# A change to a kernel

A Trainium2 kernel in raw Bass. Each change is traced through the code before it is run; then its result is given, and at the end why.

## The inputs

The reference program's inputs, by name, type and shape:

~~~text
x: float32 [128, 64, 128]
ctx_1024: float32 [128, 64, 128]
L0_xattn_Wk_w: float32 [128, 128]
L0_xattn_Wk_b: float32 [128]
L0_xattn_Wq_w: float32 [128, 128]
L0_xattn_Wq_b: float32 [128]
L0_xattn_Wv_w: float32 [128, 128]
L0_xattn_Wv_b: float32 [128]
L0_xattn_Wo_w: float32 [128, 128]
L0_xattn_Wo_b: float32 [128]
L0_ffn_qweights: int32 [6, 128, 128]
L0_ffn_scales: float32 [6, 128, 8]
L0_ffn_biases: float32 [6, 128]
L0_ffn_lora_a: float32 [6, 32, 128]
L0_ffn_lora_b: float32 [6, 128, 32]
L0_ffn_ln_gamma: float32 [3, 128]
L0_ffn_ln_beta: float32 [3, 128]
~~~

## The kernel

This version passes the check below. Parts that the changes do not touch are left out, as marked.

~~~python
from contextlib import ExitStack
import concourse.bass as bass
from concourse import mybir
F32 = mybir.dt.float32
F16 = mybir.dt.float16
BF16 = mybir.dt.bfloat16
I32 = mybir.dt.int32
ALU = mybir.AluOpType
ACT = mybir.ActivationFunctionType
AX_X = mybir.AxisListType.X
BATCH, SEQ, D = 128, 64, 128
HEADS = 16
DH = D // HEADS
TOKENS = BATCH * SEQ
P = 128
TILE = P
CHUNK = 512
TPC = CHUNK // TILE
NCHUNK = TOKENS // CHUNK
PPC = CHUNK // (2 * SEQ)
GROUPS = 4
SLOTS = HEADS // GROUPS
ROWS_PER_SLOT = DH * 2 * 2
GROUP = 16
NSC = D // GROUP
RANK = 32
NLIN = 6
NBLK = 3
EPS = 1e-5
SCALE = 1.0 / (DH ** 0.5)
STACK_DMAS = SLOTS + 2
ROW_BQ, ROW_BK, ROW_BV, ROW_BO = 0, 1, 2, 3
ROW_BL = 4
ROW_GAMMA = ROW_BL + NLIN
ROW_BETA = ROW_GAMMA + NBLK
NROWS = ROW_BETA + NBLK
BIAS_ROWS = [ROW_BV, ROW_BO, ROW_BL, ROW_BL + 2, ROW_BL + 4]
STAGES = 8
EARLY = {13: (0,), 14: (1, 2), 16: (3, 4)}
FIRST_STEP = 5
def build(nc, x, ctx_in, wk, bk, wq, bq, wv, bv, wo, bo, qw, qs, qb, la, lb, gamma, beta, out):
# ... lines 42 to 45 left out
    q_dram = nc.dram_tensor("q_parts", [NCHUNK, P, 2, 2 * CHUNK], F16, kind="Internal").ap()
    k_dram = nc.dram_tensor("k_parts", [NCHUNK, P, 2, CHUNK], F16, kind="Internal").ap()
    with ExitStack() as es:
        def sb(name, shape, dt=F32):
            return es.enter_context(nc.sbuf_tensor(name, shape, dt))
        def ps(name, shape, dt=F32):
            return es.enter_context(nc.psum_tensor(name, shape, dt))
        def sem(name):
            return es.enter_context(nc.semaphore(name))
        ident = sb("ident", [P, P])
# ... lines 56 to 63 left out
        la_in = [sb("la_in0", [P, P]), sb("la_in1", [2 * RANK, P])]
# ... lines 65 to 77 left out
        w_deq = sb("w_deq", [P, NLIN, P])
        w_eff = sb("w_eff", [P, NLIN, P])
        lb_t = [sb("lb_t0", [P, P]), sb("lb_t1", [2 * RANK, P])]
        lin_t = sb("lin_t", [P, NLIN, P])
        x_all = sb("x_all", [P, NCHUNK, TPC, D])
# ... lines 83 to 87 left out
        rstd = sb("rstd", [P, TPC])
        nmr = sb("nmr", [P, TPC])
        xln = sb("xln", [P, TPC, D])
# ... lines 91 to 115 left out
        bank = [score_ps[0][:, 0:CHUNK], score_ps[0][:, CHUNK:], score_ps[1][:, 0:CHUNK], score_ps[1][:, CHUNK:],
                att_ps[:, :], wo_ps[:, :], work0[:, :], work1[:, :]]
# ... lines 118 to 124 left out
        s_split = sem("s_split")
        s_tr = sem("s_tr")
        s_wready = sem("s_wready")
        s_pick = sem("s_pick")
        s_deq = sem("s_deq")
        s_lbt_ps = sem("s_lbt_ps")
        s_lbt = sem("s_lbt")
        s_lora = sem("s_lora")
        s_weff = sem("s_weff")
        s_lint_ps = sem("s_lint_ps")
        s_lint = sem("s_lint")
# ... lines 136 to 142 left out
        s_nmr = sem("s_nmr")
        s_xln = sem("s_xln")
        s_xln_ps = sem("s_xln_ps")
# ... lines 146 to 178 left out
        def live(c):
            return not isinstance(c, int) or 0 <= c < NCHUNK
        def some(count):
            return not isinstance(count, int) or count > 0
        def query0(pair, b):
            return 256 * (pair // 2) + SEQ * (pair % 2) + TILE * b
        def chunks(eng, body, step):
            for c in range(-3, 2):
                body(c, c % 2, c // 2)
            with eng.Fori(1, 6) as i:
                body(2 * i, 0, i)
                body(2 * i + 1, 1, i)
            for c in range(12, NCHUNK + 2):
                body(c, c % 2, c // 2)
                for t in EARLY.get(c, ()):
                    step(t, t % 2)
        def steps(eng, body):
            for t in range(FIRST_STEP, 8):
                body(t, t % 2)
            with eng.Fori(4, 8) as i:
                body(2 * i, 0)
                body(2 * i + 1, 1)
            for t in range(16, NCHUNK + STAGES - 1):
                body(t, t % 2)
        def first_layer_bank(v, t):
            return bank[6] if isinstance(t, int) and t == 2 else bank[3 - v]
        def transpose_bank(v, t):
            return bank[3] if isinstance(t, int) and t < FIRST_STEP else (None, bank[5], bank[4], bank[3])[v]
        def second_layer_bank(v, t):
            return bank[6] if isinstance(t, int) and t < FIRST_STEP else (None, bank[4], bank[3], bank[6])[v]
        block = es.enter_context(nc.Block())
        @block.sync
        def _(sp):
            sp.dma_start(x_all[:, 0, :, :], x_t[0]).then_inc(s_xin[0], 16)
            for k, src in (("q", wq), ("k", wk)):
                sp.dma_start(w_in[k][:, :], src).then_inc(s_qk_load, 16)
            sp.dma_start(ctx_sb[0][:, :, :], ctx_t[0]).then_inc(s_ctxin[0], 16)
            for r, src in ((ROW_BQ, bq), (ROW_BK, bk), (ROW_BV, bv), (ROW_BO, bo)):
                sp.dma_start(rows[r:r + 1, :], src.rearrange("(a n) -> a n", a=1)).then_inc(s_row_load, 16)
            sp.dma_start(rows[ROW_BL:ROW_BL + NLIN, :], qb).then_inc(s_row_load, 16)
            sp.dma_start(rows[ROW_GAMMA:ROW_GAMMA + NBLK, :], gamma).then_inc(s_row_load, 16)
            sp.dma_start(rows[ROW_BETA:ROW_BETA + NBLK, :], beta).then_inc(s_row_load, 16)
            sp.dma_start(x_all[:, 1, :, :], x_t[1]).then_inc(s_xin[1], 16)
            for k, src in (("v", wv), ("o", wo)):
                sp.dma_start(w_in[k][:, :], src).then_inc(s_vo_load, 16)
            def chunk(c, par, half):
                if isinstance(c, int) and c == -2:
                    sp.dma_start(x_all[:, 2:4, :, :], x_pt[:, 2:4, :, :]).then_inc(s_xin[2], 16)
                    sp.dma_start(qw_in[:, :, :], qw.rearrange("l o d -> o l d")).then_inc(s_fload, 16)
                    sp.dma_start(qs_in[:, :, :], qs.rearrange("l o s -> o l s")).then_inc(s_fload, 16)
                    la_rows = la.rearrange("l r d -> (l r) d")
                    sp.dma_start(la_in[0][:, :], la_rows[0:P, :]).then_inc(s_fload, 16)
                    sp.dma_start(la_in[1][:, :], la_rows[P:, :]).then_inc(s_fload, 16)
                    sp.dma_start(lb_in[:, :, :], lb.rearrange("l o r -> o l r")).then_inc(s_fload, 16)
                if live(c + 2):
                    sp.wait_ge(s_q_lo, c + 3)
                    sp.dma_start(q_dram[c + 2], parts[par][:, 0, :, :].rearrange("f l t -> f (l t)").unsqueeze(1)
                                 .broadcast_to([P, 2, 2 * CHUNK])).then_inc(s_q_out, 16)
                if live(c + 4):
                    if live(c + 2):
                        sp.wait_ge(s_ctx_ps, c + 3)
                    sp.dma_start(ctx_sb[par][:, :, :], ctx_t[c + 4]).then_inc(s_ctxin[par], 16)
                    if not isinstance(c, int) or c >= 0:
                        sp.dma_start(x_all[:, c + 4, :, :], x_t[c + 4]).then_inc(s_xnext[par], 16)
                if live(c + 2):
                    if live(c):
                        sp.wait_ge(s_scores, PPC * (c + 1))
                    sp.wait_ge(s_k_lo, c + 3)
                    sp.dma_start(k_dram[c + 2], parts[par][:, 1, :, :]).then_inc(s_k_out, 16)
                    if isinstance(c, int) and c < 0:
                        sp.wait_ge(s_const, c + 8)
                    sp.wait_ge(s_q_out, 16 * (c + 3))
                    src = q_dram[c + 2].rearrange("(g s j) a (l t) -> s (j a l) g t", g=GROUPS, s=SLOTS, l=2)
                    for s in range(SLOTS):
                        r = ROWS_PER_SLOT * s
                        sp.dma_start(q_stack[par][r:r + ROWS_PER_SLOT, :, s, :], src[s]).then_inc(s_stack[par], 16)
                    sp.wait_ge(s_k_out, 16 * (c + 3))
                    src = k_dram[c + 2].rearrange("(g r) l t -> (r l) g t", g=GROUPS)
                    for a in range(2):
                        sp.dma_start(k_stack[par][a:P:2, :, :], src).then_inc(s_stack[par], 16)
            def step(t, par):
                k = t - 7
                if live(k):
                    sp.wait_ge(p_out, k + 1)
                    sp.dma_start(out_t[k], x_all[:, k, :, :]).then_inc(s_store, 16)
            chunks(sp, chunk, step)
            steps(sp, step)
            sp.wait_ge(s_store, 16 * NCHUNK)
        @block.gpsimd
        def _(pool):
            nc.gpsimd.memset(ident[:, :], 0.0).then_inc(s_const, 1)
            pool.wait_ge(s_const, 1)
            nc.gpsimd.affine_select(out=ident[:, :], in_=ident[:, :], compare_op=ALU.not_equal, fill=1.0, base=0,
# ... lines 272 to 274 left out
            def chunk(c, par, half):
                if isinstance(c, int) and c == -2:
                    nc.gpsimd.memset(bias3[:, :], 0.0).then_inc(s_const, 1)
                    nc.gpsimd.memset(wo_split[:, :, :, :], 0.0).then_inc(s_const, 1)
                    nc.gpsimd.memset(q_stack[0][:, :, :, :].bitcast(F32), 0.0).then_inc(s_const, 1)
                if isinstance(c, int) and c == -1:
                    nc.gpsimd.memset(q_stack[1][:, :, :, :].bitcast(F32), 0.0).then_inc(s_const, 1)
                    for i in range(2):
                        nc.gpsimd.memset(v_diag[i][:, :], 0.0).then_inc(s_const, 1)
                for p in range(PPC):
                    n = PPC * c + p
                    mc = c - (p == 0)
                    if live(mc):
                        m = n - 1
                        pool.wait_ge(s_rz, m + 1)
                        e = probs[(p - 1) % 4]
                        nc.gpsimd.tensor_tensor(e[:, :, :], e[:, :, :],
                                                rz[(p - 1) % 4][:, :].unsqueeze(1).broadcast_to([P, HEADS, SEQ]),
                                                ALU.mult).then_inc(s_probs, 1)
                    if p == 1 and live(c + 3):
                        pool.wait_ge(s_stats, c + 4)
                        if some(c + 3):
                            pool.wait_ge(s_xln, c + 3)
                        nc.gpsimd.tensor_tensor(rstd[:, :], veps[:, :], minus_half[:, 0:TPC], ALU.pow).then_inc(s_rstd, 1)
                        pool.wait_ge(s_rstd, c + 4)
                        nc.gpsimd.tensor_tensor(nmr[:, :], negmean[:, :], rstd[:, :], ALU.mult).then_inc(s_nmr, 1)
            def norm_scales(b, lo, hi, count):
                pool.wait_ge(p_st[b], count)
                nc.gpsimd.tensor_tensor(rs2[b][:, lo:hi], ve2[b][:, lo:hi], minus_half[:, lo:hi],
                                        ALU.pow).then_inc(p_rs[b], 1)
                pool.wait_ge(p_rs[b], count)
                nc.gpsimd.tensor_tensor(nmr2[b][:, lo:hi], nm2[b][:, lo:hi], rs2[b][:, lo:hi],
                                        ALU.mult).then_inc(p_nmr[b], 1)
            def step(t, par):
# ... lines 309 to 318 left out
                if live(t):
# ... lines 320 to 326 left out
                    nc.gpsimd.tensor_tensor(z[0][par][:, :, :], z[0][par][:, :, :],
                                            nmr2[0][:, 0:TPC].unsqueeze(2).broadcast_to([P, TPC, D]),
                                            ALU.add).then_inc(p_z[0], 1)
            chunks(pool, chunk, step)
            steps(pool, step)
        @block.vector
        def _(dve):
            dve.wait_ge(s_const, 2)
            nc.vector.tensor_copy(ident_bf[:, :], ident[:, :]).then_inc(s_cast, 1)
            nc.vector.tensor_scalar(neg_ident[:, :], ident[:, :], -1.0, None, ALU.mult).then_inc(s_cast, 1)
            def small_weights():
                nc.vector.tensor_tensor(pick_a[:, :], ident[:, 0:NROWS], ident[:, 32:32 + NROWS], ALU.add).then_inc(s_pick, 1)
                dve.wait_ge(s_pick, 1)
                nc.vector.tensor_tensor(pick[:, :], pick_a[:, :], ident[:, 64:64 + NROWS], ALU.add).then_inc(s_pick, 1)
                dve.wait_ge(s_pick, 2)
                for i, r in enumerate(BIAS_ROWS):
                    nc.vector.tensor_copy(pick_row[:, i, :], pick[:, r:r + 1].broadcast_to([P, P])).then_inc(s_pick, 1)
                dve.wait_ge(s_row_load, 16 * 7)
                nc.vector.tensor_copy(rows_h[:, :].rearrange("p (h j) -> p h j", j=DH),
                                      rows[:, :].rearrange("p (j h) -> p h j", j=DH)).then_inc(s_wperm, 1)
                dve.wait_ge(s_const, 5)
                nc.vector.tensor_copy(bias3[0:NROWS, :], rows[:, :]).then_inc(s_split, 1)
                dve.wait_ge(s_split, 1)
                nc.vector.tensor_tensor(row_r1[:, :], rows[:, :], bias3[0:NROWS, :], ALU.subtract).then_inc(s_split, 1)
                dve.wait_ge(s_split, 2)
                nc.vector.tensor_copy(bias3[32:32 + NROWS, :], row_r1[:, :]).then_inc(s_split, 1)
                nc.vector.tensor_copy(row_mid[:, :], row_r1[:, :]).then_inc(s_split, 1)
                dve.wait_ge(s_split, 4)
                nc.vector.tensor_tensor(row_r2[:, :], row_r1[:, :], row_mid[:, :],
                                        ALU.subtract).then_inc(s_split, 1)
                dve.wait_ge(s_split, 5)
                nc.vector.tensor_copy(bias3[64:64 + NROWS, :], row_r2[:, :]).then_inc(s_split, 1)
                dve.wait_ge(s_vo_load, 16 * 2)
                wo_cols = w_in["o"][:, :].rearrange("p (j o u) -> p o u j", o=2, u=8)
                for o in range(2):
                    for b in range(2):
                        dst = wo_split[:, o, b, :].rearrange("p (u b j) -> p b u j", u=8, b=2)
                        nc.vector.tensor_copy(dst[:, b], wo_cols[:, o]).then_inc(s_wperm, 1)
            def feed_forward_weights():
                dve.wait_ge(s_fload, 16 * 5)
                nc.vector.tensor_scalar(w_deq[:, :, :], qw_in[:, :, :], 1.0 / 7.5, -1.0, ALU.mult,
                                        ALU.add).then_inc(s_deq, 1)
                dve.wait_ge(s_deq, 1)
                nc.vector.tensor_tensor(
                    w_deq[:, :, :].rearrange("p l (s e) -> p (l s) e", e=GROUP),
                    w_deq[:, :, :].rearrange("p l (s e) -> p (l s) e", e=GROUP),
                    qs_in[:, :, :].rearrange("p l s -> p (l s)").unsqueeze(2).broadcast_to([P, NLIN * NSC, GROUP]),
                    ALU.mult).then_inc(s_deq, 1)
                dve.wait_ge(s_lbt_ps, 2)
                nc.vector.tensor_copy(lb_t[0][:, :], bank[4][:, 0:P]).then_inc(s_lbt, 1)
                nc.vector.tensor_copy(lb_t[1][:, :], bank[5][0:2 * RANK, 0:P]).then_inc(s_lbt, 1)
                dve.wait_ge(s_deq, 2)
                for i in range(NLIN):
                    dve.wait_ge(s_lora, i + 1)
                    nc.vector.tensor_tensor(w_eff[:, i, :], bank[i % 4][:, 0:P] if i < 4 else bank[i][:, 0:P],
                                            w_deq[:, i, :], ALU.add).then_inc(s_weff, 1)
            def combine(k, bn_done, step_done, used, done, st, ag, ve, nm):
                dve.wait_ge(bn_done, k + 1)
                nc.vector.tensor_tensor(ag[:, 0, :], st[:, :, 1], st[:, :, 4], ALU.add)
                nc.vector.scalar_tensor_tensor(ag[:, 1, :], st[:, :, 2], EPS * D, st[:, :, 5], ALU.add, ALU.add)
                nc.vector.tensor_tensor(ag[:, 2, :], st[:, :, 1], st[:, :, 4], ALU.subtract).then_inc(step_done, 1)
                dve.wait_ge(step_done, 2 * k + 1)
                nc.vector.scalar_tensor_tensor(ag[:, 3, :], ag[:, 2, :], 0.25, ag[:, 2, :], ALU.mult,
                                               ALU.mult).then_inc(step_done, 1)
                dve.wait_ge(step_done, 2 * k + 2)
                if some(k):
                    dve.wait_ge(used, k)
                nc.vector.tensor_scalar(nm[:, :], ag[:, 0, :], -0.5, None, ALU.mult)
                nc.vector.scalar_tensor_tensor(ve[:, :], ag[:, 1, :], 1.0 / D, ag[:, 3, :], ALU.mult,
                                               ALU.add).then_inc(done, 1)
            def chunk(c, par, half):
                if isinstance(c, int) and c == -2:
                    small_weights()
                for p in range(PPC):
                    n = PPC * c + p
                    if isinstance(c, int) and c == -1 and p == 3:
                        feed_forward_weights()
                    if live(c):
                        dve.wait_ge(s_scores, n + 1)
                        if some(n - 1):
                            dve.wait_ge(s_shifted, n - 1)
                        nc.vector.tensor_reduce(negmax[p % 2][:, :],
                                                score_ps[p % 2][:, :].rearrange("p (h k) -> p k h", k=SEQ),
                                                AX_X, ALU.max, negate=True).then_inc(s_negmax, 1)
                    if p == 1 and live(c + 3):
                        if isinstance(c, int) and c + 3 < 3:
                            dve.wait_ge(s_xin[c + 3], 16)
                        elif not isinstance(c, int) or c + 3 >= 4:
                            dve.wait_ge(s_xnext[1 - par], 16 * (half + par))
                        for t in range(TPC):
                            ins = nc.vector.bn_stats(stats[:, t, :], x_all[:, c + 3, t, :])
                        ins.then_inc(s_bn, 1)
                        combine(c + 3, s_bn, s_aggr, s_nmr, s_stats, stats, agg, veps, negmean)
                    mc = c - (p == 0)
                    if live(mc):
                        m = n - 1
                        q = (p - 1) % 2
                        dve.wait_ge(s_exp, m + 1)
                        nc.vector.tensor_reduce(zsum[q][:, :], probs[(p - 1) % 4][:, :, :].rearrange("p h k -> p k h"),
                                                AX_X, ALU.add).then_inc(s_zsum, 1)
                        dve.wait_ge(s_zsum, m + 1)
                        if some(m - 3):
                            dve.wait_ge(s_probs, m - 3)
                        nc.vector.reciprocal(rz[(p - 1) % 4][:, :], zsum[q][:, :]).then_inc(s_rz, 1)
                    if p == 3 and live(c - 2):
                        dve.wait_ge(s_wo, c - 1)
                        nc.vector.tensor_tensor(x_all[:, c - 2, :, :],
                                                wo_ps[:, :].rearrange("p (t d) -> p t d", t=TPC),
                                                x_all[:, c - 2, :, :], ALU.add).then_inc(s_x2, 1)
            def batch_stats(b, lo, hi, count):
                combine(count - 1, p_bn[b], p_mv[b], p_nmr[b], p_st[b], st2[b][:, lo:hi, :], ag2[b][:, :, lo:hi],
                        ve2[b][:, lo:hi], nm2[b][:, lo:hi])
            def step(t, par):
                if isinstance(t, int) and t <= FIRST_STEP:
                    dve.wait_ge(s_x2, t + 1 if t < FIRST_STEP else NCHUNK)
                if live(t):
                    for i in range(TPC):
# ... lines 444 to 459 left out
                if live(t - 4) or live(t - 2):
                    ins.then_inc(p_bn[1], 1)
                    batch_stats(1, 0 if live(t - 4) else TPC, 2 * TPC if live(t - 2) else TPC, t - 1)
                for v, k in ((3, t - 7), (2, t - 5), (1, t - 3)):
                    if live(k):
                        q = (par - 2 * v - 1) % 2
                        dve.wait_ge(p_c[v], k + 1)
                        if v == 3:
                            if some(k):
                                dve.wait_ge(p_ht, k)
                        elif some(k - 1):
                            dve.wait_ge(p_h[v + 1], k - 1)
                        nc.vector.scalar_tensor_tensor(h[v][0 if v == 3 else q][:, :], second_layer_bank(v, t),
                                                       cols[:, ROW_BL + 2 * v - 1:ROW_BL + 2 * v],
                                                       h[v - 1][q][:, :], ALU.add, ALU.add).then_inc(p_h[v], 1)
                if live(t - 7):
                    k = t - 7
                    dve.wait_ge(p_ht, k + 1)
                    nc.vector.tensor_tensor(x_all[:, k, :, :], bank[5].rearrange("p (t d) -> p t d", t=TPC),
                                            x_all[:, k, :, :], ALU.add).then_inc(p_out, 1)
            chunks(dve, chunk, step)
            steps(dve, step)
        @block.scalar
        def _(act):
            def transposed(i):
                act.wait_ge(s_tr, (1, 2, 4)[i])
                nc.scalar.activation(w_t["qkv"[i]][:, :].rearrange("p (h j) -> p h j", j=DH),
                                     bank[i][:, 0:P].rearrange("p (j h) -> p h j", j=DH), ACT.Copy).then_inc(s_wready, 1)
            transposed(0)
            transposed(1)
            def feed_forward_weights():
                for i in range(NLIN):
                    act.wait_ge(s_lint_ps, i + 1)
                    nc.scalar.activation(lin_t[:, i, :], bank[i][:, 0:P] if i < 4 else bank[i % 4][:, P:2 * P],
                                         ACT.Copy).then_inc(s_lint, 1)
            def chunk(c, par, half):
                if isinstance(c, int) and c == -2:
                    act.wait_ge(s_tr, 3)
                    nc.scalar.activation(cols[:, :], bank[3][:, 0:NROWS], ACT.Copy).then_inc(s_wready, 1)
                    nc.scalar.activation(cols_h[:, :], bank[3][:, NROWS:2 * NROWS], ACT.Copy).then_inc(s_wready, 1)
                if isinstance(c, int) and c == -1:
                    transposed(2)
                    act.wait_ge(s_tr, 5)
                    nc.scalar.activation(wo_t[:, :, :, :].rearrange("p o b n -> p (o b n)"), bank[4],
                                         ACT.Copy).then_inc(s_wready, 1)
                def exponentials(p):
                    n = PPC * c + p
                    act.wait_ge(s_shifted, n + 1)
                    if some(n - 3):
                        act.wait_ge(s_pv, n - 3)
                    nc.scalar.activation(probs[p][:, :, :].rearrange("p h k -> p (h k)"), score_ps[p % 2][:, :],
                                         ACT.Exp, scale=SCALE).then_inc(s_exp, 1)
                if live(c):
                    exponentials(0)
                if live(c + 2):
                    act.wait_ge(s_ctx_ps, c + 3)
                    if some(c + 1):
                        act.wait_ge(s_v_ps, c + 1)
                    nc.scalar.activation(ctx_tr[par][:, :], work1[:, :], ACT.Copy).then_inc(s_ctx_t, 1)
                    act.wait_ge(s_xln_ps, c + 3)
                    if some(c + 2):
                        act.wait_ge(s_q_ps, c + 2)
                    nc.scalar.activation(xln_t[:, :], work0[:, :], ACT.Copy).then_inc(s_xln_t, 1)
                if live(c):
                    exponentials(1)
                if live(c + 2):
                    act.wait_ge(s_q_ps, c + 3)
                    if some(c + 1):
                        act.wait_ge(s_q_out, 16 * (c + 1))
                    if isinstance(c, int) and c == -2:
                        act.wait_ge(s_wready, 4)
                    nc.scalar.activation(parts[par][:, 0, 0, :], work0[:, :], ACT.Identity,
                                         bias=cols_h[:, ROW_BQ:ROW_BQ + 1]).then_inc(s_q_hi, 1)
                    act.wait_ge(s_q_rest, c + 3)
                    nc.scalar.activation(parts[par][:, 0, 1, :], work0[:, :], ACT.Identity,
                                         bias=cols_h[:, ROW_BQ:ROW_BQ + 1]).then_inc(s_q_lo, 1)
                if live(c - 1):
                    act.wait_ge(s_pv, PPC * c)
                    if some(c - 2):
                        act.wait_ge(s_wo, c - 2)
                    nc.scalar.activation(att_t[1 - par][:, :, :].rearrange("p o t -> p (o t)"), att_ps[:, :],
                                         ACT.Copy).then_inc(s_att_t, 1)
                if live(c):
                    exponentials(2)
                if live(c + 2):
                    act.wait_ge(s_k_ps, c + 3)
                    if some(c + 1):
                        act.wait_ge(s_k_out, 16 * (c + 1))
                    nc.scalar.activation(parts[par][:, 1, 0, :], work1[:, :], ACT.Identity,
                                         bias=cols_h[:, ROW_BK:ROW_BK + 1]).then_inc(s_k_hi, 1)
                    act.wait_ge(s_k_rest, c + 3)
                    nc.scalar.activation(parts[par][:, 1, 1, :], work1[:, :], ACT.Identity,
                                         bias=cols_h[:, ROW_BK:ROW_BK + 1]).then_inc(s_k_lo, 1)
                if isinstance(c, int) and c == -1:
                    feed_forward_weights()
                if live(c):
                    exponentials(3)
                if live(c + 1):
                    act.wait_ge(s_v_ps, c + 2)
                    if live(c - 1):
                        act.wait_ge(s_pv, PPC * c)
                    elif isinstance(c, int) and c == -1:
                        act.wait_ge(s_const, 9)
                    for b in range(2):
                        dst = v_diag[1 - par][SEQ * b:SEQ * (b + 1), :].rearrange("p (u a e) -> p u a e", a=4, e=16)
                        ins = nc.scalar.activation(
                            dst[:, :, 0:4:3, DH * b:DH * (b + 1)],
                            work0[SEQ * b:SEQ * (b + 1), :].rearrange("p (u s j) -> p u s j", s=2, j=DH), ACT.Copy)
                    ins.then_inc(s_v, 1)
                if live(c + 3):
                    act.wait_ge(s_nmr, c + 4)
                    if some(c + 3):
                        act.wait_ge(s_xln_ps, c + 3)
                    for t in range(TPC):
                        ins = nc.scalar.activation(xln[:, t, :], x_all[:, c + 3, t, :], ACT.Identity,
                                                   bias=nmr[:, t:t + 1], scale=rstd[:, t:t + 1])
                    ins.then_inc(s_xln, 1)
            def normalise(v, k, b, lo, count, src):
                act.wait_ge(p_nmr[b], count)
                if some(k):
                    act.wait_ge(p_zt[v], k)
                for t in range(TPC):
                    ins = nc.scalar.activation(z[v][0][:, t, :], src[:, TILE * t:TILE * (t + 1)], ACT.Identity,
                                               bias=nmr2[b][:, lo + t:lo + t + 1], scale=rs2[b][:, lo + t:lo + t + 1])
                ins.then_inc(p_z[v], 1)
            def step(t, par):
                for v, k in ((3, t - 7), (2, t - 5), (1, t - 3)):
                    if live(k):
                        act.wait_ge(p_zt[v], k + 1)
                        if some(k):
                            act.wait_ge(p_c[v], k)
                        nc.scalar.activation(g[v - 1][:, :], transpose_bank(v, t), ACT.Gelu,
                                             bias=cols[:, ROW_BETA + v - 1:ROW_BETA + v],
                                             scale=cols[:, ROW_GAMMA + v - 1:ROW_GAMMA + v]).then_inc(p_g[v], 1)
                if live(t - 6):
                    normalise(3, t - 6, 0, TPC, t + 1, bank[0])
                if live(t - 4):
                    normalise(2, t - 4, 1, 0, t - 1, bank[1])
                if live(t - 2):
                    normalise(1, t - 2, 1, TPC, t - 1, first_layer_bank(1, t))
                if live(t - 1):
                    k = t - 1
                    act.wait_ge(p_zt[0], k + 1)
                    if some(k - 1):
                        act.wait_ge(p_h[1], k - 1)
                    nc.scalar.activation(h[0][(par - 1) % 2][:, :], bank[7], ACT.Copy).then_inc(p_h[0], 1)
            chunks(act, chunk, step)
            steps(act, step)
        @block.tensor
        def _(pe):
            pe.wait_ge(s_const, 2)
            pe.wait_ge(s_qk_load, 16 * 2)
            for i, k in enumerate("qk"):
                nc.tensor.transpose(bank[i][:, 0:P], w_in[k][:, :], ident[:, :]).then_inc(s_tr, 1)
            pe.wait_ge(s_wperm, 1)
            nc.tensor.transpose(bank[3][:, 0:NROWS], rows[:, :], ident[0:NROWS, 0:NROWS])
            nc.tensor.transpose(bank[3][:, NROWS:2 * NROWS], rows_h[:, :],
                                ident[0:NROWS, 0:NROWS]).then_inc(s_tr, 1)
            pe.wait_ge(s_wready, 2)
            pe.wait_ge(s_cast, 2)
            def value_and_output_weights():
                pe.wait_ge(s_vo_load, 16 * 2)
                nc.tensor.transpose(bank[2][:, 0:P], w_in["v"][:, :], ident[:, :]).then_inc(s_tr, 1)
                pe.wait_ge(s_wperm, 5)
                for o in range(2):
                    for b in range(2):
                        ins = nc.tensor.transpose(bank[4][:, P * (2 * o + b):P * (2 * o + b + 1)],
                                                  wo_split[:, o, b, :], ident[:, :])
                ins.then_inc(s_tr, 1)
            def feed_forward_weights():
                pe.wait_ge(s_fload, 16 * 5)
                pe.wait_ge(s_wready, 6)
                pe.wait_ge(s_pick, 2 + len(BIAS_ROWS))
                pe.wait_ge(s_split, 6)
                lb_cols = lb_in[:, :, :].rearrange("p l r -> p (l r)")
                nc.tensor.transpose(bank[4][:, 0:P], lb_cols[:, 0:P], ident[:, :]).then_inc(s_lbt_ps, 1)
                nc.tensor.transpose(bank[5][0:2 * RANK, 0:P], lb_cols[:, P:], ident[:, :]).then_inc(s_lbt_ps, 1)
                pe.wait_ge(s_lbt, 2)
                for i in range(NLIN):
                    r = RANK * (i % 4)
                    nc.tensor.matmul(bank[i][:, 0:P], lb_t[i // 4][r:r + RANK, :], la_in[i // 4][r:r + RANK, :],
                                     start=True, stop=True).then_inc(s_lora, 1)
                for i in range(NLIN):
                    pe.wait_ge(s_weff, i + 1 if i < 4 else NLIN)
                    if i >= 4:
                        pe.wait_ge(s_lint, i - 3)
                    nc.tensor.transpose(bank[i][:, 0:P] if i < 4 else bank[i % 4][:, P:2 * P], w_eff[:, i, :],
                                        ident[:, :]).then_inc(s_lint_ps, 1)
            def bias_rows(dst, which, head_major=False):
                src = bias3[:, :].rearrange("p (j h) -> p h j", j=DH) if head_major else bias3[:, :]
                src = src.unsqueeze(1).broadcast_to([P, TPC] + list(src.shape[1:]))
                nc.tensor.matmul(dst, pick_row[:, which, :], src, start=True, stop=False, skip_group_check=True)
            def project_out(t, att):
                b, u = t % 2, t // 2
                for o in range(2):
                    ins = nc.tensor.matmul(wo_ps[:, TILE * t:TILE * (t + 1)], att[:, o, TILE * u:TILE * (u + 1)],
                                           wo_t[:, o, b, :], start=False, stop=o == 1, skip_group_check=True)
                return ins
            def chunk(c, par, half):
                if isinstance(c, int) and c == -1:
                    value_and_output_weights()
                for p in range(PPC):
                    n = PPC * c + p
                    if isinstance(c, int) and c == -1 and p == 3:
                        feed_forward_weights()
                    mc, mp = (c, p + 1) if p < 3 else (c + 1, 0)
                    if live(mc):
                        m = n + 1
                        mpar = mp % 2
                        mb = par if p < 3 else 1 - par
                        if mp == 0:
                            mh = half if par == 0 else half + 1
                            pe.wait_ge(s_stack[mb], 16 * STACK_DMAS * (mh + 1))
                            if isinstance(c, int) and c == -1:
                                pe.wait_ge(s_lint, NLIN)
                        if some(m - 1):
                            pe.wait_ge(s_exp, m - 1)
                        for grp in range(GROUPS):
                            for b in range(2):
                                q0, k0 = query0(mp, b), TILE * mp + SEQ * b
                                ins = nc.tensor.matmul(
                                    score_ps[mpar][SEQ * b:SEQ * (b + 1), 256 * grp:256 * (grp + 1)],
                                    k_stack[mb][:, grp, k0:k0 + SEQ], q_stack[mb][:, grp, :, q0:q0 + SEQ],
                                    start=grp % 2 == 0, stop=False, skip_group_check=True)
                        ins.then_inc(s_scores, 1)
                    if live(c):
                        pe.wait_ge(s_negmax, n + 1)
                        for o in range(2):
                            ins = nc.tensor.matmul(score_ps[p % 2][:, CHUNK * o:CHUNK * (o + 1)], ident_bf[:, :],
                                                   negmax[p % 2][:, :].unsqueeze(1).broadcast_to([P, 8, SEQ]),
                                                   start=False, stop=True, skip_group_check=True)
                        ins.then_inc(s_shifted, 1)
                    if p == 0 and live(c + 2):
                        pe.wait_ge(s_ctxin[par], 16 * (half + 2))
                        if some(c + 2):
                            pe.wait_ge(s_k_lo, c + 2)
                        dst = work1[:, :].rearrange("p (u v b k) -> p u b v k", u=2, v=2, b=2)
# ... lines 697 to 707 left out
                    if p == 3 and live(c + 1):
# ... lines 709 to 717 left out
                        ins.then_inc(s_v_ps, 1)
                    mc, mp = (c, p - 2) if p >= 2 else (c - 1, p + 2)
                    if live(mc):
                        m = n - 2
                        mb = par if p >= 2 else 1 - par
                        pe.wait_ge(s_probs, m + 1)
                        if mp == 0:
                            pe.wait_ge(s_v, mc + 1)
                            if some(mc):
                                pe.wait_ge(s_att_t, mc)
                        for o in range(2):
                            for s in range(2):
                                for grp in range(4):
                                    hd = 8 * o + 2 * grp + s
                                    v0 = 32 * (HEADS * mp + hd)
                                    c0 = 256 * o + SEQ * mp
                                    ins = nc.tensor.matmul(
                                        att_ps[32 * grp:32 * (grp + 1), c0:c0 + SEQ], v_diag[mb][:, v0:v0 + 32],
                                        probs[mp][:, hd, :], start=(mp == 0 and o == 0 and s == 0),
                                        stop=False, skip_group_check=True, tile_position=(0, 32 * grp))
                        ins.then_inc(s_pv, 1)
                    if p == 0 and live(c + 2):
                        pe.wait_ge(s_xln, c + 3)
                        if some(c + 1):
                            pe.wait_ge(s_v, c + 1)
                        for t in range(TPC):
                            ins = nc.tensor.transpose(work0[:, TILE * t:TILE * (t + 1)], xln[:, t, :], ident[:, :])
                        ins.then_inc(s_xln_ps, 1)
                    if p == 1 and live(c + 2):
                        pe.wait_ge(s_q_hi, c + 3)
                        nc.tensor.matmul(work0[:, :], neg_ident[:, :], parts[par][:, 0, 0, :], start=False, stop=True,
                                         skip_group_check=True).then_inc(s_q_rest, 1)
                    if p == 2 and live(c + 2):
                        pe.wait_ge(s_k_hi, c + 3)
                        nc.tensor.matmul(work1[:, :], neg_ident[:, :], parts[par][:, 1, 0, :], start=False, stop=True,
                                         skip_group_check=True).then_inc(s_k_rest, 1)
                    if p == 3 and live(c - 1):
                        pe.wait_ge(s_att_t, c)
                        if some(c - 1):
                            pe.wait_ge(s_x2, c - 1)
                        bias_rows(wo_ps[:, :], 1)
                        project_out(0, att_t[1 - par])
                    if p < 3 and live(c - 2):
                        ins = project_out(p + 1, att_t[par])
                        if p == 2:
                            ins.then_inc(s_wo, 1)
            def transpose_z(v, k, dst, i=0):
                pe.wait_ge(p_z[v], k + 1)
                for t in range(TPC):
                    ins = nc.tensor.transpose(dst[:, TILE * t:TILE * (t + 1)], z[v][i][:, t, :], ident[:, :])
                ins.then_inc(p_zt[v], 1)
            def first_layer(v, hk, dst):
                bias_rows(dst, 1 + v)
                for t in range(TPC):
                    ins = nc.tensor.matmul(dst[:, TILE * t:TILE * (t + 1)], hk[:, TILE * t:TILE * (t + 1)],
                                           lin_t[:, 2 * v - 2, :], start=False, stop=True, skip_group_check=True)
                ins.then_inc(p_y[v], 1)
            def step(t, par):
                if isinstance(t, int):
                    if t == 1:
                        pe.wait_ge(s_k_lo, NCHUNK)
# ... lines 779 to 823 left out
_INS = ["x", "ctx_1024", "L0_xattn_Wk_w", "L0_xattn_Wk_b", "L0_xattn_Wq_w", "L0_xattn_Wq_b", "L0_xattn_Wv_w",
        "L0_xattn_Wv_b", "L0_xattn_Wo_w", "L0_xattn_Wo_b", "L0_ffn_qweights", "L0_ffn_scales", "L0_ffn_biases",
        "L0_ffn_lora_a", "L0_ffn_lora_b", "L0_ffn_ln_gamma", "L0_ffn_ln_beta"]
def kernel(**inputs):
# ... lines 828 to 833 left out
    for name in _INS:
        a = _np.ascontiguousarray(inputs[name])
        arrays[f"in_{name}"] = a
        args.append(nc.dram_tensor(f"in_{name}", a.shape, _mybir.dt.from_np(a.dtype), kind="ExternalInput").ap())
    args.append(nc.dram_tensor("out_0", (BATCH, SEQ, D), F32, kind="ExternalOutput").ap())
# ... lines 839 to 842 left out
~~~

## The check

Each version is built for the chip and then run in the instruction-level simulator with its race detector on. The run must end, and the outputs must be finite and agree with the reference within bounds. A version can fail by a data race, a semaphore race, a deadlock, NaN or inf, wrong values, a read of memory that it has not written, or a refusal by the build. The simulator fills memory that was never written with NaN and refuses most reads of bytes that still belong to an earlier tile. The race detector takes semaphore waits and drains, with what follows from them, as order. Queue order serves between TensorE's matmuls and transposes, except in the row-tile case below; on another engine it does not order a compute instruction's write after an earlier compute instruction's read, whatever the distance. It also counts as data races, when nothing orders them, two engines on one PSUM bank and 32-partition quadrant, reads included; two matmuls from different row tiles of one tiling mode into one bank and quadrant; and two Pool instructions in which different Q7 cores both read or both write the same 16 partitions, the cores being counted from each operand's start partition. A wait on an engine's compute instruction covers its earlier compute instructions. Most reads of SBUF or PSUM bytes last written under another tensor's name are refused, padding included.

## Change 1, to the kernel above

~~~diff
--- before.py
+++ after.py
@@ -200,6 +200,9 @@
                 body(2 * i + 1, 1)
             for t in range(16, NCHUNK + STAGES - 1):
                 body(t, t % 2)
+        def layer_bank(i, use):
+            q = P * (2 * use + i // 4)
+            return bank[i % 4][:, q:q + P]
         def first_layer_bank(v, t):
             return bank[6] if isinstance(t, int) and t == 2 else bank[3 - v]
         def transpose_bank(v, t):
@@ -373,13 +376,13 @@
                     qs_in[:, :, :].rearrange("p l s -> p (l s)").unsqueeze(2).broadcast_to([P, NLIN * NSC, GROUP]),
                     ALU.mult).then_inc(s_deq, 1)
                 dve.wait_ge(s_lbt_ps, 2)
-                nc.vector.tensor_copy(lb_t[0][:, :], bank[4][:, 0:P]).then_inc(s_lbt, 1)
-                nc.vector.tensor_copy(lb_t[1][:, :], bank[5][0:2 * RANK, 0:P]).then_inc(s_lbt, 1)
+                nc.vector.tensor_copy(lb_t[0][:, :], bank[0][:, 0:P]).then_inc(s_lbt, 1)
+                nc.vector.tensor_copy(lb_t[1][:, :], bank[1][0:2 * RANK, 0:P]).then_inc(s_lbt, 1)
                 dve.wait_ge(s_deq, 2)
                 for i in range(NLIN):
                     dve.wait_ge(s_lora, i + 1)
-                    nc.vector.tensor_tensor(w_eff[:, i, :], bank[i % 4][:, 0:P] if i < 4 else bank[i][:, 0:P],
-                                            w_deq[:, i, :], ALU.add).then_inc(s_weff, 1)
+                    nc.vector.tensor_tensor(w_eff[:, i, :], layer_bank(i, 0), w_deq[:, i, :],
+                                            ALU.add).then_inc(s_weff, 1)
             def combine(k, bn_done, step_done, used, done, st, ag, ve, nm):
                 dve.wait_ge(bn_done, k + 1)
                 nc.vector.tensor_tensor(ag[:, 0, :], st[:, :, 1], st[:, :, 4], ALU.add)
@@ -397,10 +400,10 @@
             def chunk(c, par, half):
                 if isinstance(c, int) and c == -2:
                     small_weights()
+                if isinstance(c, int) and c == -1:
+                    feed_forward_weights()
                 for p in range(PPC):
                     n = PPC * c + p
-                    if isinstance(c, int) and c == -1 and p == 3:
-                        feed_forward_weights()
                     if live(c):
                         dve.wait_ge(s_scores, n + 1)
                         if some(n - 1):
@@ -487,11 +490,10 @@
                                      bank[i][:, 0:P].rearrange("p (j h) -> p h j", j=DH), ACT.Copy).then_inc(s_wready, 1)
             transposed(0)
             transposed(1)
-            def feed_forward_weights():
-                for i in range(NLIN):
+            def transposed_layers(layers):
+                for i in layers:
                     act.wait_ge(s_lint_ps, i + 1)
-                    nc.scalar.activation(lin_t[:, i, :], bank[i][:, 0:P] if i < 4 else bank[i % 4][:, P:2 * P],
-                                         ACT.Copy).then_inc(s_lint, 1)
+                    nc.scalar.activation(lin_t[:, i, :], layer_bank(i, 1), ACT.Copy).then_inc(s_lint, 1)
             def chunk(c, par, half):
                 if isinstance(c, int) and c == -2:
                     act.wait_ge(s_tr, 3)
@@ -551,9 +553,17 @@
                     nc.scalar.activation(parts[par][:, 1, 1, :], work1[:, :], ACT.Identity,
                                          bias=cols_h[:, ROW_BK:ROW_BK + 1]).then_inc(s_k_lo, 1)
                 if isinstance(c, int) and c == -1:
-                    feed_forward_weights()
+                    transposed_layers(range(NLIN))
                 if live(c):
                     exponentials(3)
+                if live(c + 3):
+                    act.wait_ge(s_nmr, c + 4)
+                    if some(c + 3):
+                        act.wait_ge(s_xln_ps, c + 3)
+                    for t in range(TPC):
+                        ins = nc.scalar.activation(xln[:, t, :], x_all[:, c + 3, t, :], ACT.Identity,
+                                                   bias=nmr[:, t:t + 1], scale=rstd[:, t:t + 1])
+                    ins.then_inc(s_xln, 1)
                 if live(c + 1):
                     act.wait_ge(s_v_ps, c + 2)
                     if live(c - 1):
@@ -566,14 +576,6 @@
                             dst[:, :, 0:4:3, DH * b:DH * (b + 1)],
                             work0[SEQ * b:SEQ * (b + 1), :].rearrange("p (u s j) -> p u s j", s=2, j=DH), ACT.Copy)
                     ins.then_inc(s_v, 1)
-                if live(c + 3):
-                    act.wait_ge(s_nmr, c + 4)
-                    if some(c + 3):
-                        act.wait_ge(s_xln_ps, c + 3)
-                    for t in range(TPC):
-                        ins = nc.scalar.activation(xln[:, t, :], x_all[:, c + 3, t, :], ACT.Identity,
-                                                   bias=nmr[:, t:t + 1], scale=rstd[:, t:t + 1])
-                    ins.then_inc(s_xln, 1)
             def normalise(v, k, b, lo, count, src):
                 act.wait_ge(p_nmr[b], count)
                 if some(k):
@@ -626,25 +628,21 @@
                         ins = nc.tensor.transpose(bank[4][:, P * (2 * o + b):P * (2 * o + b + 1)],
                                                   wo_split[:, o, b, :], ident[:, :])
                 ins.then_inc(s_tr, 1)
-            def feed_forward_weights():
+            def low_rank_columns():
                 pe.wait_ge(s_fload, 16 * 5)
-                pe.wait_ge(s_wready, 6)
-                pe.wait_ge(s_pick, 2 + len(BIAS_ROWS))
-                pe.wait_ge(s_split, 6)
                 lb_cols = lb_in[:, :, :].rearrange("p l r -> p (l r)")
-                nc.tensor.transpose(bank[4][:, 0:P], lb_cols[:, 0:P], ident[:, :]).then_inc(s_lbt_ps, 1)
-                nc.tensor.transpose(bank[5][0:2 * RANK, 0:P], lb_cols[:, P:], ident[:, :]).then_inc(s_lbt_ps, 1)
+                nc.tensor.transpose(bank[0][:, 0:P], lb_cols[:, 0:P], ident[:, :]).then_inc(s_lbt_ps, 1)
+                nc.tensor.transpose(bank[1][0:2 * RANK, 0:P], lb_cols[:, P:], ident[:, :]).then_inc(s_lbt_ps, 1)
+            def low_rank_products():
                 pe.wait_ge(s_lbt, 2)
+                pe.wait_ge(s_wready, 5)
                 for i in range(NLIN):
                     r = RANK * (i % 4)
-                    nc.tensor.matmul(bank[i][:, 0:P], lb_t[i // 4][r:r + RANK, :], la_in[i // 4][r:r + RANK, :],
+                    nc.tensor.matmul(layer_bank(i, 0), lb_t[i // 4][r:r + RANK, :], la_in[i // 4][r:r + RANK, :],
                                      start=True, stop=True).then_inc(s_lora, 1)
-                for i in range(NLIN):
-                    pe.wait_ge(s_weff, i + 1 if i < 4 else NLIN)
-                    if i >= 4:
-                        pe.wait_ge(s_lint, i - 3)
-                    nc.tensor.transpose(bank[i][:, 0:P] if i < 4 else bank[i % 4][:, P:2 * P], w_eff[:, i, :],
-                                        ident[:, :]).then_inc(s_lint_ps, 1)
+            def transpose_layer(i):
+                pe.wait_ge(s_weff, i + 1)
+                nc.tensor.transpose(layer_bank(i, 1), w_eff[:, i, :], ident[:, :]).then_inc(s_lint_ps, 1)
             def bias_rows(dst, which, head_major=False):
                 src = bias3[:, :].rearrange("p (j h) -> p h j", j=DH) if head_major else bias3[:, :]
                 src = src.unsqueeze(1).broadcast_to([P, TPC] + list(src.shape[1:]))
@@ -658,10 +656,18 @@
             def chunk(c, par, half):
                 if isinstance(c, int) and c == -1:
                     value_and_output_weights()
+                    low_rank_columns()
                 for p in range(PPC):
                     n = PPC * c + p
-                    if isinstance(c, int) and c == -1 and p == 3:
-                        feed_forward_weights()
+                    if isinstance(c, int) and c == -1:
+                        if p == 1:
+                            low_rank_products()
+                        elif p == 3:
+                            for i in range(4, NLIN):
+                                transpose_layer(i)
+                            pe.wait_ge(s_wready, 6)
+                            pe.wait_ge(s_pick, 2 + len(BIAS_ROWS))
+                            pe.wait_ge(s_split, 6)
                     mc, mp = (c, p + 1) if p < 3 else (c + 1, 0)
                     if live(mc):
                         m = n + 1
@@ -743,6 +749,9 @@
                         for t in range(TPC):
                             ins = nc.tensor.transpose(work0[:, TILE * t:TILE * (t + 1)], xln[:, t, :], ident[:, :])
                         ins.then_inc(s_xln_ps, 1)
+                    if isinstance(c, int) and c == -1 and p in (1, 2):
+                        transpose_layer(2 * p - 2)
+                        transpose_layer(2 * p - 1)
                     if p == 1 and live(c + 2):
                         pe.wait_ge(s_q_hi, c + 3)
                         nc.tensor.matmul(work0[:, :], neg_ident[:, :], parts[par][:, 0, 0, :], start=False, stop=True,
~~~

### Trace

1. The diff, hunk by hunk.
- Hunk 1 adds `layer_bank(i, use)`: `bank[i % 4]`, columns `q:q+128`, `q = 128*(2*use + i//4)`.
- Hunk 2 (VectorE): the `lb_t` copies read `bank[0]` and `bank[1]` instead of `bank[4]` and `bank[5]`; the `w_eff` adds read `layer_bank(i, 0)`.
- Hunk 3 (VectorE): `feed_forward_weights()` moves from `c == -1, p == 3` to the start of chunk -1.
- Hunk 4 (ScalarE): the `lin_t` copies read `layer_bank(i, 1)`, still after `s_lint_ps >= i + 1`.
- Hunks 5 and 6 (ScalarE): the `xln` block moves ahead of the `v_diag` block.
- Hunk 7 (TensorE): the setup splits into `low_rank_columns`, `low_rank_products` and `transpose_layer`. The `s_wready >= 6`, `s_pick` and `s_split` waits leave the head, `s_wready >= 5` is added, the `s_weff` wait becomes `i + 1` for all i, and the `s_lint >= i - 3` wait is removed.
- Hunks 8 and 9 (TensorE): columns at the start of chunk -1, products at the top of p=1, layers 0 and 1 in p=1, layers 2 and 3 in p=2, layers 4 and 5 at the top of p=3, followed by the three moved waits.

2. The new bank map. `bank[0]` to `bank[3]` are the four 512-column halves of `score_ps[0]` and `score_ps[1]`.
- use 0: i=0..3 gives banks 0..3, columns 0:128; i=4 gives bank 0, 128:256; i=5 gives bank 1, 128:256.
- use 1: i=0..3 gives banks 0..3, columns 256:384; i=4 gives bank 0, 384:512; i=5 gives bank 1, 384:512.

All ranges lie inside one bank and are disjoint by address. Layers 0 and 4 now share bank 0, and layers 1 and 5 share bank 1. Before the change the six products had six banks. The Trainium skill, page "PSUM — Partial Sum Buffer", states that two engines on one bank and quadrant collide even at disjoint columns, reads included. The steps below therefore go by bank.

3. `low_rank_columns`: are banks 0 and 1 free? Their earlier readers are ScalarE's `transposed(0)` and `transposed(1)`, the first two increments of `s_wready`. TensorE's preamble has `pe.wait_ge(s_wready, 2)`, which orders the transposes after both reads. `lb_in` is covered by `s_fload >= 80`. The VectorE copies follow `dve.wait_ge(s_lbt_ps, 2)` and read the 128 and 64 partitions just written. These accesses are ordered.

4. `low_rank_products`, first four trips. `s_lbt >= 2` puts the matmuls after the VectorE reads of banks 0 and 1. `s_wready` counts q, k (2), `cols`, `cols_h` (4), `transposed(2)` (5), `wo_t` (6). So `s_wready >= 5` covers the read of bank 2 and the two reads of bank 3. Trips i=0..3 use r = 0, 32, 64, 96: four row tiles into four different banks, each over all 128 partitions.

5. Trip i=4 against VectorE. The six matmuls are issued with no wait between them.
- i=0: writes bank 0, 0:128, `s_lora` becomes 1.
- i=4: r=0, writes bank 0, 128:256, all four quadrants, `s_lora` becomes 5.
- VectorE i=0: `dve.wait_ge(s_lora, 1)`, then `tensor_tensor(w_eff[:, 0, :], layer_bank(0, 0), ...)` reads bank 0 on all four quadrants.

Is the VectorE read ordered with matmul 4? VectorE's wait names only matmul 0, so it covers nothing later. TensorE's waits before matmul 4 are `s_lbt >= 2` and `s_wready >= 5`. `s_lbt` comes from the `lb_t` copies, which precede the add in VectorE's queue. The first `s_weff` wait on TensorE is in `transpose_layer(0)`, after all six matmuls. No semaphore joins the two in either direction. TensorE write and VectorE read meet in bank 0 unordered, which the check counts as a data race.

6. Trip i=5 repeats it. Matmul 5 (r=32) writes bank 1, 128:256, while VectorE i=1 reads bank 1, 0:128, after `s_lora >= 2` only. Between TensorE instructions there is no row-tile conflict among the products: matmuls 0 and 4 both have r=0, and 1 and 5 both have r=32. The accumulation bits do no harm either. `start=True` on matmul 4 clears the bits of bank 0 but not the data, and each product is a single start-and-stop matmul.

7. `transpose_layer(0)` and `(1)` in p=1. `transpose_layer(0)` waits `s_weff >= 1` and writes bank 0, 256:384. VectorE's add for i=4 reads bank 0, 128:256, after `s_lora >= 5`, and raises `s_weff` to 5. A wait for 1 does not cover it, and VectorE waits on no `s_lint_ps`. That is a second unordered pair in bank 0. Layer 1 (`s_weff >= 2`) against the add for i=5 is the same pair in bank 1. Layers 2 and 3 wait `s_weff >= 3` and `>= 4`, after the only VectorE readers of banks 2 and 3, and are ordered.

8. `transpose_layer(4)` and `(5)` at p=3, with the `s_lint` wait removed. Layer 4 writes bank 0, 384:512, after `s_weff >= 5`. ScalarE's copy for i=0 reads bank 0, 256:384, after `s_lint_ps >= 1`. The old line `pe.wait_ge(s_lint, i - 3)` ordered this pair. In ScalarE's chunk -1 the copies come after the `s_k_lo` activation, and TensorE's `s_lint >= NLIN` wait comes after the transposes. No printed line orders the pair. Lines 697 to 717 are left out, so a wait there cannot be seen; the finding of step 5 does not depend on them, because no omitted line falls between matmul 0 and matmul 4.

9. Can a hang come before the race? VectorE at the start of chunk -1 waits `s_lbt_ps >= 2`, which TensorE gives at the start of its chunk -1. TensorE's chunk -2 needs `s_xln >= 1`, from chunk -3 statistics, already issued. VectorE then waits for `s_lora`, which needs TensorE through p=0 of chunk -1. There `pe.wait_ge(s_xln, 2)` depends on ScalarE's chunk -2 `xln` block, with `s_nmr >= 2` fed by VectorE's chunk -2 statistics, issued earlier. `s_wready >= 5` comes at the start of ScalarE's chunk -1, after `s_tr >= 4`. On the printed lines TensorE reaches the products.

10. The moved `xln` block keeps its waits, `s_nmr >= c + 4` and `s_xln_ps >= c + 3`. TensorE gives the latter at p=0 of the same chunk after `s_v >= c + 1`, which ScalarE raised one chunk earlier, so no cycle forms. At c=-1 `s_nmr >= 3` needs VectorE's p=1 statistics, behind the adds that TensorE's p=1 releases; this resolves.

11. The moved waits `s_pick >= 7`, `s_split >= 6` and `s_wready >= 6` now sit at p=3 of chunk -1, before the value projection that `live(c + 1)` first enables there. That code is left out. The printed `bias_rows` and `project_out` calls come later still.

12. Weighing. The new operands are legal, PSUM slices inside existing tensors, so a build refusal is not indicated. The first fault met is in step 5: matmul 4 writes bank 0 while the VectorE add for layer 0 reads it, with no ordering on any schedule. Steps 6, 7 and 8 add further bank conflicts of the same kind. The forecast is failure by a data race on PSUM bank 0.

Verdict before the run: it fails with a data race (chance of passing: 3 in 100).

### Result

The version failed with a data race.

~~~text
PsumBankConflict: PSUM bank conflict (core 0): DVE READ(score_ps0) and the earlier PE WRITE(score_ps0) both use PSUM bank 0, partitions 0-31, and nothing orders them: the earlier instruction is PE instruction #36 and engine DVE is only synchronized with PE instructions through #32.
Prior Instruction I-2795 :  PE Matmult out=[dt.float32@score_ps0_set+128:[[1024, 128], [1, 128]]] in=[dt.float32@la_in1_set:[[128, 32], [1, 128]], dt.float32@lb_t1_set:[[128, 32], [1, 128]]] start_tensor_calc=True stop_tensor_calc=True tile_size=(32, 128) tile_position=(0, 0)  update:S[s_lora]++1
Current Instruction I-782 : DVE TensorTensor wait:S[s_lora]>=1 out=[dt.float32@w_eff_set:[[768, 128], [1, 128]]] in=[dt.float32@score_ps0_set:[[1024, 128], [1, 128]], dt.float32@w_deq_set:[[768, 128], [1, 128]]] op=AluOpType.add  update:S[s_weff]++1
~~~

## Trying a fix

Step 5 found this fault: PE #36 is the fifth product, at `score_ps0_set+128`, and I-782 is the DVE add for layer 0, which waits only for `s_lora>=1`. Steps 6 to 8 name the related pairs in banks 0 and 1, and the patch orders those too.

~~~diff
--- before.py
+++ after.py
@@ -639,8 +639,12 @@
                 for i in range(NLIN):
                     r = RANK * (i % 4)
+                    if i >= 4:
+                        pe.wait_ge(s_weff, i - 3)
                     nc.tensor.matmul(layer_bank(i, 0), lb_t[i // 4][r:r + RANK, :], la_in[i // 4][r:r + RANK, :],
                                      start=True, stop=True).then_inc(s_lora, 1)
             def transpose_layer(i):
-                pe.wait_ge(s_weff, i + 1)
+                pe.wait_ge(s_weff, NLIN)
+                if i >= 4:
+                    pe.wait_ge(s_lint, i - 3)
                 nc.tensor.transpose(layer_bank(i, 1), w_eff[:, i, :], ident[:, :]).then_inc(s_lint_ps, 1)
             def bias_rows(dst, which, head_major=False):
~~~

Products 4 and 5 now follow adds 0 and 1, every transpose follows all six adds, and transposes 4 and 5 follow ScalarE copies 0 and 1. The new risk is deadlock. Adds 0 and 1 need only products already issued, and the copies need only printed TensorE work through p=2, likely including `s_k_ps` from the left-out lines. A further race behind the first one remains possible, for the moved `xln` block or the p=3 waits. Chance of passing: 88 in 100.

The patched version passed the check.

The run passed: the waits cure the fault and keep the packing (not run on a chip); no hunk was tested alone. Lost are the overlaps of product 4 with add 0 and layer 0's transpose with later adds. `dve.wait_ge(s_lora, NLIN)` would order the products instead. "need only products already issued" omits `dve.wait_ge(s_deq, 2)`; "printed TensorE work" is wrong: ScalarE waits for `s_ctx_ps`, `s_q_ps` and `s_k_ps` ahead of the copies, and the lines that raise them are left out, so that part of the deadlock argument was a guess.

## Why change 1 failed

The rule comes from the Trainium skill, page "PSUM — Partial Sum Buffer": two engines on one bank and quadrant need ordering even at disjoint columns. Before the change `bank[i][:, 0:P]` gave each product its own bank, so waiting for `s_lora >= i + 1` was enough. A chip is harmed when the two accesses overlap in time: that page reports a collision error and wrong reads (not run).

The trace in hindsight. Step 5 decided it and named the reported pair. The result bears out step 9: no hang came before the products. The pairs of steps 6, 7 and 8 are not shown by the message and were not run separately. The patched version orders them: product 5 follows `s_weff >= 2`, the layer transposes follow `s_weff >= 6`, and those of layers 4 and 5 follow `s_lint >= 1` and `>= 2`. The trace missed one more kind: ScalarE's copy of layer 0 reads bank 0 with no order against VectorE's add for layer 4, and the copy of layer 1 and the add for layer 5 meet likewise in bank 1. Two reads by different engines count too, and the wait for `s_weff >= 6` before the transposes orders them. Steps 7, 8, 9 and 11 rested partly on left-out lines of TensorE's `chunk`; step 5 did not.

To carry over. When a change packs several matmul outputs into one PSUM bank, check each per-item wait such as `s_lora >= i + 1`: the reader must be ordered with every TensorE write into that bank and quadrant, not only with the one that wrote its columns, and with every access there by the other reading engine.
